# A change to a kernel

A Trainium2 kernel in raw Bass. Each change is traced through the code before it is run; then its result is given, and at the end why.

## The inputs

The reference program's inputs, by name, type and shape:

~~~text
x: float32 [8, 256, 512]
ctx_2048: float32 [8, 256, 512]
L0_attn_Wq: float32 [16, 512, 32]
L0_attn_bq: float32 [16, 32]
L0_attn_Wk: float32 [16, 512, 32]
L0_attn_bk: float32 [16, 32]
L0_attn_Wv: float32 [16, 512, 32]
L0_attn_bv: float32 [16, 32]
L0_attn_Wo: float32 [512, 512]
L0_attn_bo: float32 [512]
L0_xattn_ssm_kernel: float32 [32, 512]
L0_xattn_D: float32 [32]
L0_ffn_router_weight: float32 [8, 512]
L0_ffn_gate_up_proj: float32 [8, 704, 512]
L0_ffn_down_proj: float32 [8, 512, 352]
L0_ffn_sh_gate_w: float32 [1408, 512]
L0_ffn_sh_up_w: float32 [1408, 512]
L0_ffn_sh_down_w: float32 [512, 1408]
L0_ffn_shared_gate_w: float32 [1, 512]
L1_attn_Wq: float32 [512, 512]
L1_attn_bq: float32 [512]
L1_attn_Wk: float32 [512, 128]
L1_attn_bk: float32 [128]
L1_attn_Wv: float32 [512, 128]
L1_attn_bv: float32 [128]
L1_attn_Wo: float32 [512, 512]
L1_attn_bo: float32 [512]
L1_xattn_Wq: float32 [512, 512]
L1_xattn_bq: float32 [512]
L1_xattn_Wk: float32 [512, 512]
L1_xattn_bk: float32 [512]
L1_xattn_Wv: float32 [512, 512]
L1_xattn_bv: float32 [512]
L1_xattn_Wo: float32 [512, 512]
L1_xattn_bo: float32 [512]
L1_ffn_w_gate: float32 [2048, 512]
L1_ffn_w_up: float32 [2048, 512]
L1_ffn_w_down: float32 [512, 2048]
~~~

## The kernel

This version passes the check below. Parts that the changes do not touch are left out, as marked.

~~~python
from contextlib import ExitStack
import numpy as np
import concourse.bass as bass
from concourse import mybir
from concourse.alu_op_type import AluOpType as ALU
F32 = mybir.dt.float32
F32R = mybir.dt.float32r
BF16 = mybir.dt.bfloat16
I32 = mybir.dt.int32
F8 = mybir.dt.float8e4
ACT = mybir.ActivationFunctionType
AX_X = mybir.AxisListType.X
P = 128
B, T, D = 8, 256, 512
NT = T // P
KC = D // P
H, DH = 16, 32
HG = P // DH
NG = H // HG
# ... lines 20 to 29 left out
        self.eng, self.sem, self.it, self.n, self.k = eng, sem, it, per_iteration, 0
# ... lines 31 to 34 left out
    def after(self, k=None):
# ... lines 36 to 46 left out
    def sb(self, name, shape, dt):
        return self.ctx.enter_context(self.nc.sbuf_tensor(f"{self.tag}_{name}", shape, dt))
# ... lines 49 to 55 left out
def mm3(nc, out, lhs, rhs, first, last):
    nc.tensor.matmul(out, lhs[0], rhs[0], start=first, stop=False)
# ... lines 58 to 80 left out
def wait(eng, sem, count):
    if not isinstance(count, int) or count > 0:
        eng.wait_ge(sem, count)
def attention(nc, c, tag, kind, x_in, x_out, w):
    gqa, cross = kind == "gqa", kind == "cross"
    causal = not cross
    scale = 1.0 if gqa else DH ** -0.5
    out_scale = D ** -0.5 if gqa else 1.0
    KV = 4 * DH if gqa else D
    J = DH // 2
    with ExitStack() as ctx:
        room = Room(nc, ctx, tag)
        sb, sem = room.sb, room.sem
        names = ["wq", "wkv", "wo"] if gqa else ["wv", "wq", "wk", "wo"]
        width = {"wq": D, "wk": D, "wv": D, "wkv": 2 * KV, "wo": D}
# ... lines 96 to 98 left out
        if gqa:
            bq_row = sb("bq_row", [P, D], F32)
            bkv_row = sb("bkv_row", [P, 2 * KV], F32)
# ... lines 102 to 109 left out
        xT = (sb("xT_hi", [P, KC, T], F32R), sb("xT_lo", [P, KC, T], F32R))
        if cross:
            c_sb = sb("c_sb", [P, KC, T], F32)
            cT = (sb("cT_hi", [P, KC, T], F32R), sb("cT_lo", [P, KC, T], F32R))
        else:
            cT = xT
        qT = sb("qT", [P, KC, T], BF16 if gqa else F32)
        kT = sb("kT", [P, NG, T], BF16 if gqa else F32)
        if gqa:
            q_sb = sb("q_sb", [P, NT, D], F32)
            qc_sb = sb("qc_sb", [P, NT, D], F32)
            qs_sb = sb("qs_sb", [P, NT, D], F32)
            q16 = sb("q16", [P, NT, D], BF16)
            k_sb = sb("k_sb", [P, NT, KV], F32)
            kc_sb = sb("kc_sb", [P, NT, KV], F32)
            ks_sb = sb("ks_sb", [P, NT, KV], F32)
# ... lines 126 to 131 stand in the diff
        nmax = sb("nmax", [P, 2, 2, NT], F32)
        rowsum = sb("rowsum", [P, PB, 2, NT], F32)
        rsum = sb("rsum", [P, 2, 2, NT], F32)
        oT = (sb("oT_hi", [P, KC, T], F32R), sb("oT_lo", [P, KC, T], F32R))
        r_sb = sb("r_sb", [P, NT, D], F32)
        stats = sb("stats", [P, NT, 6], F32)
        mv = sb("mv", [P, NT, 2], F32)
        veps = sb("veps", [P, NT], F32)
        rstd = sb("rstd", [P, NT], F32)
# ... lines 141 to 143 left out
        ring_ps = room.ps("ring_ps", [P, 2, 512], F32)
# ... lines 145 to 152 left out
        turned, rotated = sem("turned"), sem("rotated")
        v_ready, v_last_ready = sem("v_ready"), sem("v_last_ready")
        s_full, max_ready, exp_ready = sem("s_full"), sem("max_ready"), sem("exp_ready")
        normed, o_hi = sem("normed"), sem("o_hi")
        ring_full, ring_done = sem("ring_full"), sem("ring_done")
        stats_ready, var_ready, rstd_ready = sem("stats_ready"), sem("var_ready"), sem("rstd_ready")
        y_ready, y_stored = sem("y_ready"), sem("y_stored")
        scaled_rope, inverted, mean_ready = sem("scaled_rope"), sem("inverted"), sem("mean_ready")
        spare = sem("spare")
        U = H // 2
        keys = [P if causal and tt == 0 else T for tt in range(NT)]
# ... lines 164 to 175 stand in the diff
        NEXT_X = 2
        class Round:
            def __init__(self, b, units=True, has_next=True, has_prev=True):
                self.b, self.units, self.has_next, self.has_prev = b, units, has_next, has_prev
                if units:
                    order = [j for n in range(U) for j in (JOBS_S[n], JOBS_T[n]) if j]
                    self.jobs = [j for j in order if (has_prev if j in PREV else has_next)]
                else:
                    self.jobs = FIRST if has_next else PREV
                n, p = len(FIRST), len(PREV)
                if not units and has_next:
                    self.base = 0
                elif not has_prev:
                    self.base = n
                elif units:
                    self.base = (b - 1) * (n + p) + 2 * n
                else:
                    self.base = (B - 2) * (n + p) + 2 * n + p
            def count(self, job):
                return self.base + self.jobs.index(job) + 1
            def count_before(self, job):
                if isinstance(self.b, int) and self.b <= 1:
                    before = FIRST if self.b == 0 else Round(0, has_prev=False).jobs
                else:
                    before = Round(2).jobs
                return self.base - len(before) + before.index(job) + 1
            def count_x(self, job):
                return (self.b + 1) * NEXT_X + job[1] + 1
            def bank(self, job):
                if self.units:
                    return job_ps[:, self.jobs.index(job) % 2, :], 1
                return s_ps[:, self.jobs.index(job) % 4, :], 3
        def rounds(eng, run):
            run(Round(-1, units=False, has_prev=False))
            run(Round(0, has_prev=False))
            run(Round(1))
            with eng.Fori(2, B - 2) as b:
                run(Round(b))
# ... lines 214 to 232 stand in the diff
            return ap[bass.ds(b, 1)].rearrange("o p t d -> (o p) t d")
        block = ctx.enter_context(nc.Block())
        @block.sync
        def _(sp):
            def load(b):
                sp.dma_start(x_sb[:, :, :], batch_of(x_rows, b)).then_inc(x_loaded, 16)
                if cross:
                    wait(sp, c_lo, b)
                    sp.dma_start(c_sb[:, :, :], w["ct"][bass.ds(b, 1)].rearrange("o (k p) t -> p (o k) t", p=P)).then_inc(c_loaded, 16)
            def run(r):
                if not r.units and r.has_next:
                    load(0)
                    for n, name in enumerate(names):
# ... lines 246 to 249 left out
                        if n == 0:
                            sp.dma_start(bo_row[:, :], row_of(w["bo"], D)).then_inc(small_in, 16)
                            if gqa:
                                sp.dma_start(bq_row[:, :], row_of(w["bq"], D)).then_inc(small_in, 16)
                                sp.dma_start(bkv_row[:, :], row_of(w["bkv"], 2 * KV)).then_inc(small_in, 16)
# ... lines 255 to 262 left out
                if r.has_next and not (isinstance(r.b, int) and r.b == B - 2):
                    sp.wait_ge(job_full, r.count(("X", 1)))
                    load(r.b + 2)
                if r.units:
                    wait(sp, xr_used, r.b)
                    sp.dma_start(xr_sb[:, :, :], batch_of(x_rows, r.b)).then_inc(xr_loaded, 16)
                if r.has_prev:
# ... lines 270 to 274 left out
        def _(pool):
            pool.wait_ge(small_in, 80 if gqa else 64)
            VG = KV // NG
            def run(r):
                b = r.b
                def normalise(u, b):
                    pool.wait_ge(inverted, b * U + u + 1)
# ... lines 282 to 287 left out
                def context_lo():
                    pool.wait_ge(c_hi, b + 2)
                    nc.gpsimd.tensor_tensor(cT[1][:, :, :], c_sb[:, :, :], cT[0][:, :, :].bitcast(F32),
                                            ALU.subtract).then_inc(c_lo, 1)
                def times_sin(what):
                    job, src, dst, heads = [(("Q", 1), q_sb, qs_sb, H), (("KV", 1), k_sb, ks_sb, NG)][what]
                    pool.wait_ge(job_done, r.count(job))
                    for t in range(NT):
                        x = src[:, t, :].rearrange("p (h r j) -> p h r j", r=2, j=J)
                        s = dst[:, t, :].rearrange("p (h r j) -> p h r j", r=2, j=J)
                        sn = sin[:, t:t + 1, :].to_broadcast([P, heads, J])
                        nc.gpsimd.tensor_tensor(s[:, :, 0, :], x[:, :, 1, :], sn, ALU.mult)
                        last = nc.gpsimd.tensor_tensor(s[:, :, 1, :], x[:, :, 0, :], sn, ALU.mult)
# ... lines 301 to 313 stand in the diff
                def residual():
                    pool.wait_ge(xr_loaded, 16 * b + 16)
                    for t in range(NT):
                        nc.gpsimd.tensor_tensor(xr_sb[:, t, :], xr_sb[:, t, :], bo_row[:, :], ALU.add).then_inc(xr_ready, 1)
                if not r.units:
                    if r.has_next:
                        if cross:
                            context_lo()
                        if gqa:
                            times_sin(0)
                            times_sin(1)
                    if r.has_prev:
                        normalise(U - 1, b - 1)
                        root()
                    return
                for u in range(U):
                    if u:
# ... lines 331 to 345 stand in the diff
                    if u == 7:
                        residual()
            rounds(pool, run)
        @block.tensor
        def _(pe):
            def run(r):
                b = r.b
                def transposed(out, t, src):
# ... lines 354 to 366 left out
                def turn16(out, src):
                    out = out.bitcast(BF16).rearrange("p (k t) -> p k t", t=T)
# ... lines 369 to 373 left out
                def weights(name):
                    if not r.units:
                        pe.wait_ge(w_lo, names.index(name) + 1)
                def do(job):
                    if job not in r.jobs:
                        return
                    what, i = job
                    out, held = r.bank(job)
                    wait(pe, job_done, r.count(job) - 1 - held)
                    if what in NEEDS and i < len(NEEDS[what]):
                        pe.wait_ge(job_done, r.count(NEEDS[what][i]))
                    if what == "X":
                        if i == 0:
                            pe.wait_ge(x_loaded, b * 16 + 32)
                        last = transposed(out, i, x_sb)
                    elif what == "V":
                        weights("wv")
                        if cross and i == 0:
                            pe.wait_ge(c_lo, b + 2)
                        last = project(out, "wv", cT, i)
                    elif what == "Q":
                        weights("wq")
                        last = project(out, "wq", xT, i)
                    elif what == "KV":
                        weights("wkv")
                        last = project(out[:, 0:2 * KV], "wkv", xT, i)
# ... lines 400 to 406 stand in the diff
                        if cross and i == 0:
                            pe.wait_ge(c_lo, b + 2)
                        project_t(out[:, 0:T], "wq", xT, i)
                        last = project_t(out[:, T:2 * T], "wk", cT, i)
                    elif what == "TQ":
                        pe.wait_ge(rotated, (b + 1) * 2 + 1)
                        last = turn16(out, q16[:, :, :])
                    elif what == "TK":
                        pe.wait_ge(rotated, (b + 1) * 2 + 2)
                        last = turn16(out, k16[:, :, :, :, :].rearrange("p t g h d -> p t (g h d)"))
                    last.then_inc(job_full, 1)
                def scores(u):
                    g = u // 2
                    if u == 0 and not r.has_prev:
                        pe.wait_ge(job_done, r.base)
                    if gqa and u == 0:
                        pe.wait_ge(job_done, r.count_before(("TK", 0)))
                    if not gqa and u % 2 == 0:
                        pe.wait_ge(job_done, r.count_before(("QK", g)))
                    wait(pe, exp_ready, b * U + u - 1)
                    for tt in range(NT):
                        for a in range(2):
                            q = 2 * (u % 2) + a
                            rows = slice(q * DH, (q + 1) * DH)
                            last = nc.tensor.matmul(s_ps[:, 2 * (u % 2) + a, place[tt]:place[tt] + keys[tt]],
                                                    qT[rows, g, tt * P:(tt + 1) * P], kT[rows, g, 0:keys[tt]],
                                                    start=tt == 0, stop=tt == NT - 1 and not causal)
                    if causal:
                        for a in range(2):
                            o = s_ps[:, 2 * (u % 2) + a, :].rearrange("p (c s) -> p c s", s=P)[:, 0:3:2, :]
                            last = nc.tensor.matmul(o, c.ident16[:, :], c.mask4[:, 0:2, P:2 * P], start=False, stop=True)
                    last.then_inc(s_full, 1)
# ... lines 439 to 470 stand in the diff
                    if r.has_next:
                        pe.wait_ge(w_lo, len(names))
# ... lines 473 to 481 stand in the diff
                    if r.has_prev or not turned_at(u)[1]:
                        turn(turned_at(u)[0], b - turned_at(u)[1])
                    if not early:
                        do(JOBS_T[u])
            rounds(pe, run)
        @block.scalar
        def _(act):
            def run(r):
                b = r.b
                def split_context():
                    act.wait_ge(c_loaded, b * 16 + 32)
                    wait(act, job_full, r.base)
                    nc.scalar.activation(cT[0][:, :, :], c_sb[:, :, :], ACT.Copy).then_inc(c_hi, 1)
                def split_x(job):
# ... lines 496 to 498 left out
                    ps, _ = r.bank(job)
# ... lines 500 to 502 left out
                def exponentials(u):
                    act.wait_ge(max_ready, b * U + u + 1)
# ... lines 505 to 511 left out
                if not r.units:
                    if r.has_next:
                        if cross:
                            split_context()
                        for n, name in enumerate(names):
                            act.wait_ge(w_in[n], 16)
                            nc.scalar.activation(W[name][0][:, :, :], stage[:, n % 2, :, 0:width[name]],
                                                 ACT.Copy).then_inc(w_hi, 1)
                            if n == 0:
                                split_x(("X", 0))
                                split_x(("X", 1))
                                act.wait_ge(small_in, 80 if gqa else 64)
                    return
# ... lines 525 to 533 stand in the diff
        @block.vector
        def _(dve):
            def run(r):
                b = r.b
                def empty(job):
                    if job not in r.jobs:
                        return
                    what, i = job
                    ps, _ = r.bank(job)
                    dve.wait_ge(job_full, r.count(job))
                    if what == "X":
                        dve.wait_ge(job_hi, r.count_x(job))
                        dst = [a[:, :, i * P:(i + 1) * P] for a in xT]
                        last = nc.vector.tensor_tensor(dst[1], ps.rearrange("p (k t) -> p k t", t=P),
                                                       dst[0].bitcast(F32), ALU.subtract)
                    elif what == "QK":
# ... lines 550 to 561 stand in the diff
                        last = nc.vector.tensor_copy(qT[:, :, :], ps.bitcast(BF16).rearrange("p (k t) -> p k t", t=T))
                    elif what == "TK":
                        last = nc.vector.tensor_copy(kT[:, :, :], ps.bitcast(BF16).rearrange("p (g t) -> p g t", t=T))
                    elif what == "Y":
                        if i == 0:
                            dve.wait_ge(xr_ready, b * NT)
                        last = nc.vector.tensor_tensor(r_sb[:, i, :], ps, xr_sb[:, i, :], ALU.add)
                    last.then_inc(job_done, 1)
                def times_cos(what):
                    dve.wait_ge(job_done, r.count([("Q", 1), ("KV", 1)][what]))
                    src, dst, heads = [(q_sb, qc_sb, H), (k_sb, kc_sb, NG)][what]
                    for t in range(NT):
                        x = src[:, t, :].rearrange("p (h j) -> p h j", j=J)
                        d = dst[:, t, :].rearrange("p (h j) -> p h j", j=J)
                        last = nc.vector.tensor_tensor(d, x, cos[:, t:t + 1, :].to_broadcast([P, 2 * heads, J]), ALU.mult)
                    last.then_inc(scaled_rope, 1)
                def rotate(what):
                    dve.wait_ge(turned, (b + 1) * 2 + what + 1)
                    dve.wait_ge(scaled_rope, (b + 1) * 2 + what + 1)
                    for t in range(NT):
                        for i, op in ((0, ALU.subtract), (1, ALU.add)):
                            if what == 0:
# ... lines 584 to 586 left out
                            else:
                                part = [a[:, t, :].rearrange("p (g r j) -> p g r j", r=2, j=J)[:, :, i, :].unsqueeze(2)
                                        .to_broadcast([P, NG, HG, J]) for a in (kc_sb, ks_sb)]
                                last = nc.vector.tensor_tensor(k16[:, t, :, :, i * J:(i + 1) * J], *part, op)
                    last.then_inc(rotated, 1)
                def row_max(u):
                    dve.wait_ge(s_full, b * U + u + 1)
                    banks = s_ps[:, 2 * (u % 2):2 * (u % 2) + 2, :]
                    if causal:
                        for tt in range(NT):
                            last = nc.vector.tensor_reduce(nmax[:, u % 2, :, tt:tt + 1], banks[:, :, place[tt]:place[tt] + keys[tt]],
                                                           AX_X, ALU.max, negate=True)
                    else:
                        last = nc.vector.tensor_reduce(nmax[:, u % 2, :, :], banks.rearrange("p a (t s) -> p a t s", s=T),
                                                       AX_X, ALU.max, negate=True)
                    last.then_inc(max_ready, 1)
                def invert(u, b):
                    dve.wait_ge(exp_ready, b * U + u + 1)
# ... lines 605 to 618 stand in the diff
                def layernorm(stage_of):
                    if not r.has_prev:
                        return
                    if stage_of == 0:
                        dve.wait_ge(job_done, r.count(("Y", NT - 1)))
                        for t in range(NT):
                            last = nc.vector.bn_stats(stats[:, t, :], r_sb[:, t, :])
                        last.then_inc(stats_ready, 1)
                    elif stage_of == 1:
                        dve.wait_ge(stats_ready, b)
                        dve.sem_inc(xr_used, 1)
                        for t in range(NT):
                            last = nc.vector.bn_aggr(mv[:, t, :], stats[:, t, :])
                        last.then_inc(mean_ready, 1)
                    elif stage_of == 2:
                        dve.wait_ge(mean_ready, b)
                        nc.vector.tensor_scalar(veps[:, :], mv[:, :, 1], LN_EPS, None, ALU.add).then_inc(var_ready, 1)
                    elif stage_of == 3:
                        dve.wait_ge(rstd_ready, b)
                        wait(dve, y_stored, 16 * b - 16)
                        for t in range(NT):
                            last = nc.vector.tensor_scalar(y_sb[:, t, :], r_sb[:, t, :], mv[:, t, 0:1], rstd[:, t:t + 1],
                                                           ALU.subtract, ALU.mult)
                        last.then_inc(y_ready, 1)
# ... lines 643 to 651 stand in the diff
                            dve.wait_ge(w_hi, n + 1)
                            nc.vector.tensor_tensor(W[name][1][:, :, :], stage[:, n % 2, :, 0:width[name]],
                                                    W[name][0][:, :, :].bitcast(F32), ALU.subtract).then_inc(w_lo, 1)
                            if n == 0:
                                empty(("X", 0))
                                empty(("X", 1))
                                dve.wait_ge(small_in, 80 if gqa else 64)
                    for job in r.jobs:
                        if job[0] != "X":
                            empty(job)
                        if job == ("Q", 1):
                            times_cos(0)
                        if job == ("KV", 1):
                            times_cos(1)
                            rotate(0)
                            rotate(1)
                    if r.has_prev:
                        for i in range(4):
# ... lines 670 to 683 stand in the diff
                        copy_turned(turned_at(u)[0], b - turned_at(u)[1])
                    if not (gqa and u == U - 1):
                        empty(JOBS_T[u])
# ... lines 687 to 700 stand in the diff
PAIRS = CW * (CW + 1) // 2
PAIR0 = [sum(CW - j for j in range(i)) for i in range(CW)]
PAD = P - 1
def convolution(nc, c, tag, x_in, x_out, kernels, gains, keys, sorted_x, sorted_y):
    with ExitStack() as outer:
        room = Room(nc, outer, tag)
        sb, sem = room.sb, room.sem
        x_sb = sb("x_sb", [P, B * NT, D], F32)
        qT = sb("qT", [P, LC, B, CH, CW], F32)
# ... lines 710 to 712 left out
        with ExitStack() as ctx:
# ... lines 714 to 717 left out
            turned, copied = room.sem("turned"), room.sem("copied")
# ... lines 719 to 730 left out
            def _(pe):
                for n in range(N):
# ... lines 733 to 737 left out
                    last.then_inc(turned, 1)
            @block.vector
            def _(dve):
                dve.sem_inc(copied, 2)
                with dve.Fori(0, N // 2) as i:
                    for u in range(2):
                        n = i * 2 + u
                        dve.wait_ge(turned, n + 1)
# ... lines 746 to 907 left out
        with ExitStack() as ctx:
# ... lines 909 to 919 left out
            copied, turned = sem("copied"), sem("turned")
# ... lines 921 to 939 left out
            def _(act):
                act.sem_inc(turned, 2)
                with act.Fori(0, N // 2) as i:
                    for u in range(2):
                        n = i * 2 + u
                        act.wait_ge(turned, n + 1)
# ... lines 946 to 949 left out
            def _(pe):
                with pe.Fori(0, N // 2) as i:
                    for u in range(2):
# ... lines 953 to 957 left out
                        last.then_inc(turned, 1)
# ... lines 959 to 965 left out
            def _(dve):
                dve.sem_inc(summed, 2)
                dve.sem_inc(y_ready, 2)
                def statistics(i, u):
                    n = i * 2 + u
                    dve.wait_ge(turned, n + 3)
# ... lines 972 to 999 left out
E = 8
# ... lines 1001 to 1004 left out
TOKENS = B * T
UNITS = 2 * TOKENS // ROWS + E - 1
SORTED = (UNITS + 1 + TOKENS // ROWS) * ROWS
TILES = TOKENS // P
class Mlp:
    def __init__(self, nc, room, c, chunks):
        self.nc, self.c, self.F = nc, c, chunks
        sb, ps, sem = room.sb, room.ps, room.sem
# ... lines 1013 to 1020 left out
        self.x_in, self.turned = sem("x_in"), sem("turned")
# ... lines 1022 to 1027 left out
        last = f - 3 if f >= 3 else max(x for x in range(self.F) if x % 3 == f) - self.F
        eng.wait_ge(sem, s * self.F + last + 1 + 3)
    def turn(self, pe, s):
        pe.wait_ge(self.x_in, s * 16 + 16)
        pe.wait_ge(self.xT_lo, s + 1)
        for t in range(UT):
            for k in range(KC):
                last = self.nc.tensor.transpose(self.t_ps[:, k, t * P:(t + 1) * P], self.x_sb[:, t, k * P:(k + 1) * P],
                                                self.c.ident[:, :])
        last.then_inc(self.turned, 1)
# ... lines 1038 to 1058 left out
    def split_x_hi(self, act, s):
        act.wait_ge(self.turned, s + 1)
# ... lines 1061 to 1084 left out
        sb, sem = room.sb, room.sem
# ... lines 1086 to 1150 left out
def moe(nc, c, tag, x_in, x_out, w, sorted_x, sorted_y, shared_sum, mx_weights, mx_quantised):
    with ExitStack() as outer:
# ... lines 1153 to 1160 left out
        with ExitStack() as ctx:
# ... lines 1162 to 1168 left out
            index = sb("index", [P, TILES, 8], mybir.dt.uint32)
            best = sb("best", [P, 2, TILES], F32)
            iota = sb("iota", [P, E], F32)
            before = sb("before", [P, P], BF16)
# ... lines 1173 to 1179 left out
            units = sb("units", [P, E], F32)
            first = sb("first", [P, E], F32)
# ... lines 1182 to 1187 left out
            turned, copied, scored, kept = sem("turned"), sem("copied"), sem("scored"), sem("kept")
# ... lines 1189 to 1192 left out
            def _(sp):
                sp.dma_start(router[:, :, :], w["router"].rearrange("p (k e) -> p k e", k=KC)).then_inc(router_in, 16)
                with sp.Fori(0, TILES // 2) as i:
                    for u in range(2):
                        n = i * 2 + u
                        sp.wait_ge(turned, n + 1)
# ... lines 1199 to 1209 left out
            def _(act):
                act.sem_inc(turned, 2)
                act.sem_inc(copied, 2)
                with act.Fori(0, TILES // 2) as i:
                    for u in range(2):
                        n = i * 2 + u
                        act.wait_ge(turned, n + 3)
# ... lines 1217 to 1221 left out
            def _(pe):
                pe.sem_inc(scored, 2)
                pe.wait_ge(router_in, 16)
                def turn(i, u):
                    n = i * 2 + u
                    pe.wait_ge(x_loaded[u], i * 16 + 16)
                    pe.wait_ge(copied, n + 1)
                    for k in range(KC):
                        last = nc.tensor.transpose(t_ps[:, u, k, :], x_sb[:, u, k * P:(k + 1) * P], c.ident[:, :])
                    last.then_inc(turned, 1)
# ... lines 1232 to 1239 left out
                turn(0, 0)
                with pe.Fori(0, TILES // 2 - 1) as i:
                    for u in range(2):
                        turn(i + u, 1 - u)
                        score(i, u)
                turn(TILES // 2 - 1, 1)
# ... lines 1246 to 1257 left out
            def _(dve):
# ... lines 1259 to 1274 left out
                for n in range(TILES):
                    last = nc.vector.max_index(index[:, n, :], top[:, n, :], logits[:, n, 0:E])
                step(last)
                wide = [P, TILES, E]
                for a in range(2):
                    last = nc.vector.tensor_copy(best[:, a, :], index[:, :, a])
# ... lines 1281 to 1296 left out
                step(nc.vector.tensor_scalar(units[:, :], count_i[:, :], 1.0, None, ALU.max))
                step(nc.vector.memset(first[:, 0:1], 0.0))
                for e in range(1, E):
                    step(nc.vector.tensor_tensor(first[:, e:e + 1], first[:, e - 1:e], units[:, e - 1:e], ALU.add))
                nc.vector.tensor_copy(table[:, 0:E], units[:, :])
                nc.vector.tensor_copy(table[:, E:2 * E], first[:, :])
                begin = first[:, :].rearrange("p (o e) -> p o e", o=1).to_broadcast(wide)
# ... lines 1304 to 1309 left out
        with ExitStack() as ctx:
# ... lines 1311 to 1333 left out
            def _(sp):
                def load(s):
                    sp.wait_ge(m.turned, s)
# ... lines 1337 to 1363 left out
                sp.wait_ge(m.turned, NU)
# ... lines 1365 to 1400 left out
            def _(pe):
                m.turn(pe, 0)
                with pe.Fori(0, NU) as s:
# ... lines 1404 to 1408 left out
                    m.turn(pe, s + 1)
# ... lines 1410 to 1478 left out
        with ExitStack() as ctx:
# ... lines 1480 to 1512 left out
            def _(sp):
                def load(s):
                    sp.wait_ge(m.turned, s)
# ... lines 1516 to 1559 left out
            def _(pe):
                m.turn(pe, 0)
                def unit(s, u):
                    for f in range(EC):
                        m.up(pe, s, f, wu[u])
                    m.turn(pe, s + 1)
                    for f in range(EC):
                        m.down(pe, s, f, wd[u])
                def end_expert(units):
                    pe.wait_ge(m.h_used, units * EC + 3)
# ... lines 1570 to 1732 left out
def mx_ffn(nc, c, tag, x_in, x_out, weights):
# ... lines 1734 to 1736 left out
    with ExitStack() as outer:
        wT = Room(nc, outer, tag).sb("wT", [P, NW, KC, P], BF16)
        with ExitStack() as ctx:
# ... lines 1740 to 1745 left out
            turned = sem("turned")
# ... lines 1747 to 1753 left out
            def _(sp):
# ... lines 1755 to 1758 left out
                with sp.Fori(1, STEPS // R) as i:
                    for u in range(R):
                        sp.wait_ge(turned, i * R + u - R + 1)
# ... lines 1762 to 1764 left out
            def _(pe):
                pe.sem_inc(copied[0], 1)
                pe.sem_inc(copied[1], 1)
                with pe.Fori(0, STEPS // R) as i:
                    for u in range(R):
# ... lines 1770 to 1775 left out
                        last.then_inc(turned, 1)
# ... lines 1777 to 1779 left out
            def _(act):
                with act.Fori(0, STEPS // 2) as i:
                    act.wait_ge(turned, i * 2 + 1)
# ... lines 1783 to 1785 left out
            def _(dve):
                with dve.Fori(0, STEPS // 2) as i:
                    dve.wait_ge(turned, i * 2 + 2)
                    nc.vector.tensor_scalar(*into_wT(i * 2 + 1, 1), 1.0, None, ALU.mult).then_inc(copied[1], 1)
        with ExitStack() as ctx:
# ... lines 1791 to 1888 left out
            def _(pe):
                def turn_x(n, u):
                    pe.wait_ge(x_quant, n + 3)
                    pe.wait_ge(x_copied, n + 1)
                    wait(pe, i_copied, (n - 1) * NJ + 2)
# ... lines 1894 to 1924 left out
                def steps(n, u, before, after):
                    for j in range(NJ):
# ... lines 1927 to 1931 left out
                        elif before:
# ... lines 1933 to 1949 left out
            def _(act):
# ... lines 1951 to 1966 left out
                def steps(n, u, before, after):
                    for j in range(NJ):
# ... lines 1969 to 1973 left out
                        elif before:
# ... lines 1975 to 1986 left out
            def _(dve):
# ... lines 1988 to 2016 left out
                def rescale_chunk(n, j):
                    wait(dve, i_copied, n * NJ + j - 1)
                    dve.sem_inc(idle, 1)
                    rescale(j % 2, i_step, n * NJ + j, iq[:, j, :], i_quant)
                def rescale_x(n):
                    wait(dve, x_turned, n)
# ... lines 2023 to 2119 left out
def attention_layout(kind, a):
# ... lines 2121 to 2124 left out
    if kind == "cross":
        w = {f"w{n}": a[f"L1_xattn_W{n}"].T for n in "qkvo"}
        w |= {f"b{n}": a[f"L1_xattn_b{n}"] for n in "qkvo"}
        return w | {"ct": np.transpose(a["ctx_2048"], (0, 2, 1))}
    def halves(v, heads):
        v = v.reshape(v.shape[:-1] + (heads, DH // 2, 2))
        return np.swapaxes(v, -1, -2).reshape(v.shape[:-3] + (heads * DH,))
    freqs = (10000.0 ** -(np.arange(0, D, 2, dtype=np.float32) / np.float32(D))).astype(np.float32)[:DH // 2]
    angles = np.outer(np.arange(T, dtype=np.float32), freqs)
    return {
        "wq": halves(a["L1_attn_Wq"], H), "bq": halves(a["L1_attn_bq"], H),
        "wkv": np.concatenate([halves(a["L1_attn_Wk"], NG), a["L1_attn_Wv"]], 1),
        "bkv": np.concatenate([halves(a["L1_attn_bk"], NG), a["L1_attn_bv"]]),
# ... lines 2138 to 2140 left out
def build(nc, dram, out):
    with ExitStack() as ctx:
# ... lines 2143 to 2153 left out
        attention(nc, c, "gqa", "gqa", x[3], x[4], part("gqa_"))
        attention(nc, c, "cross", "cross", x[4], x[5], part("cross_"))
        mx_ffn(nc, c, "mx", x[5], x[6], mx_quantised)
def kernel(**inputs):
# ... lines 2158 to 2161 left out
    for prefix, laid_out in (("mha_", attention_layout("mha", a)), ("conv_", convolution_layout(a)),
                             ("moe_", moe_layout(a)), ("gqa_", attention_layout("gqa", a)),
                             ("cross_", attention_layout("cross", a)), ("mx_", mx_layout(a))):
# ... lines 2165 to 2172 left out
    return r.results[0]["out_y"].reshape(B, T, D)
~~~

## The check

Each version is built for the chip and then run in the instruction-level simulator with its race detector on. The run must end, and the outputs must be finite and agree with the reference within bounds. A version can fail by a data race, a semaphore race, a deadlock, NaN or inf, wrong values, a read of memory that it has not written, or a refusal by the build. The simulator fills memory that was never written with NaN and refuses most reads of bytes that still belong to an earlier tile.

## Change 1, to the kernel above

~~~diff
--- before.py
+++ after.py
@@ -126,6 +126,7 @@
             k16 = sb("k16", [P, NT, NG, HG, DH], BF16)
         v_new = sb("v_new", [P, NT, KV], F32)
         v_sb = sb("v_sb", [P, NT, KV], F32)
+        v_last = sb("v_last", [P, NT, KV // NG], F32)
         PB = 4
         p_sb = sb("p_sb", [P, PB, 2, NT, T], F32)
         pT_sb = sb("pT_sb", [P, 2, HG, 512], F32)
@@ -164,12 +165,14 @@
         place = [0, keys[0]]
         S_COLS = sum(keys)
         if gqa:
-            JOBS_S = [("X", 0), ("Q", 0), ("Q", 1), ("Y", 0), ("KV", 0), ("KV", 1), None, ("TQ", 0)]
-            JOBS_T = [("X", 1), None, None, ("Y", 1), None, None, None, ("TK", 0)]
+            JOBS_S = [("X", 0), ("Q", 0), ("Q", 1), ("KV", 1), ("Y", 0), ("Y", 1), None, ("TQ", 0)]
+            JOBS_T = [("X", 1), None, ("KV", 0), None, None, None, None, ("TK", 0)]
+            Y_STEP = 5
             FIRST = [("X", 0), ("X", 1), ("Q", 0), ("Q", 1), ("KV", 0), ("KV", 1), ("TQ", 0), ("TK", 0)]
         else:
-            JOBS_S = [("X", 0), None, ("QK", 0), ("Y", 0), ("QK", 1), ("V", 0), ("QK", 2), ("V", 1)]
-            JOBS_T = [("X", 1), None, None, ("Y", 1), None, None, None, ("QK", 3)]
+            JOBS_S = [("X", 0), None, ("V", 0), ("QK", 1), ("Y", 0), ("QK", 2), ("V", 1), None]
+            JOBS_T = [("X", 1), ("QK", 0), None, None, ("Y", 1), None, None, ("QK", 3)]
+            Y_STEP = 4
             FIRST = [("X", 0), ("X", 1), ("V", 0), ("V", 1), ("QK", 0), ("QK", 1), ("QK", 2), ("QK", 3)]
         NEEDS = {"V": [("X", 0), ("X", 1)], "QK": [("X", 1)], "Q": [("X", 1)], "KV": [("X", 1)]}
         PREV = [("Y", 0), ("Y", 1)]
@@ -214,19 +217,25 @@
             run(Round(B - 2))
             run(Round(B - 1, has_next=False))
             run(Round(B, units=False, has_next=False))
-        ring = []
+        ring = [("turned", 1, 0), ("turned", 1, 1)]
         for g in range(NG):
-            ring += [("turned", u, a) for u in (2 * g, 2 * g + 1) for a in range(2)] + [("out", g, 0)]
+            ring += [("turned", (2 * g + 2) % U, a) for a in range(2)] + [("out", g, 0)]
+            if g < NG - 1:
+                ring += [("turned", 2 * g + 3, a) for a in range(2)]
         RING = len(ring)
         assert RING % 2 == 0
+        BEFORE = 3
+        def ring_at(what, n, a, b):
+            i = ring.index((what, n, a)) + BEFORE - (RING if what == "turned" and n == 0 else 0)
+            return b * RING + i, i % 2
         blocks = [(s, tt) for s in range(NT) for tt in range(NT) if s * P < keys[tt]]
         PT_COLS = len(blocks) * P
         def turned_at(u):
             return (u - 2, 0) if u >= 2 else (U + u - 2, 1)
         def out_at(u):
-            if u % 2:
+            if u % 2 == 0:
                 return None
-            return (u // 2 - 2, 0) if u >= 4 else (NG + u // 2 - 2, 1)
+            return (u // 2 - 2, 0) if u >= 5 else (NG + u // 2 - 2, 1)
         x_rows = x_in.rearrange("(b t p) d -> b p t d", p=P, t=NT)
         y_rows = x_out.rearrange("(b t p) d -> b p t d", p=P, t=NT)
         def batch_of(ap, b):
@@ -301,13 +310,18 @@
                     last.then_inc(turned, 1)
                 def take_values():
                     pool.wait_ge(job_done, r.count_before(("KV", 1) if gqa else ("V", 1)))
-                    wait(pool, ring_full, (b - 1) * RING + ring.index(("out", NG - 2, 0)) + 1)
+                    if r.has_prev:
+                        pool.wait_ge(ring_full, ring_at("out", NG - 2, 0, b - 1)[0] + 1)
+                    wait(pool, v_last_ready, b)
                     pool.sem_inc(spare, 1)
                     nc.gpsimd.tensor_copy(v_sb[:, :, 0:KV - VG], v_new[:, :, 0:KV - VG]).then_inc(v_ready, 1)
+                    nc.gpsimd.tensor_copy(v_last[:, :, :], v_new[:, :, KV - VG:KV]).then_inc(v_ready, 1)
                 def take_last_values():
-                    wait(pool, ring_full, b * RING)
+                    if r.has_prev:
+                        pool.wait_ge(ring_full, ring_at("out", NG - 1, 0, b - 1)[0] + 1)
+                    pool.wait_ge(v_ready, 2 * b + 2)
                     pool.sem_inc(spare, 1)
-                    nc.gpsimd.tensor_copy(v_sb[:, :, KV - VG:KV], v_new[:, :, KV - VG:KV]).then_inc(v_last_ready, 1)
+                    nc.gpsimd.tensor_copy(v_sb[:, :, KV - VG:KV], v_last[:, :, :]).then_inc(v_last_ready, 1)
                 def root():
                     pool.wait_ge(var_ready, b)
                     nc.gpsimd.tensor_tensor(rstd[:, :], veps[:, :], c.half[:, 0:NT], ALU.pow).then_inc(rstd_ready, 1)
@@ -331,15 +345,15 @@
                         normalise(u - 1, b)
                     elif r.has_prev:
                         normalise(U - 1, b - 1)
+                    if u == 0 and cross and r.has_next:
+                        context_lo()
                     if u == 1:
                         take_values()
-                        if cross and r.has_next:
-                            context_lo()
                     if u == 3:
                         take_last_values()
                     if gqa and r.has_next and u == 3:
                         times_sin(0)
-                    if gqa and r.has_next and u == 6:
+                    if gqa and r.has_next and u == 4:
                         times_sin(1)
                     if u == 6 and r.has_prev:
                         root()
@@ -400,7 +414,7 @@
                     elif what == "Y":
                         weights("wo")
                         if i == 0:
-                            pe.wait_ge(ring_done, b * RING)
+                            pe.wait_ge(ring_done, ring_at("out", NG - 1, 0, b - 1)[0] + 1)
                         last = project(out, "wo", oT, i)
                     elif what == "QK":
                         weights("wk")
@@ -439,32 +453,35 @@
                 def turn(u, b):
                     pe.wait_ge(normed, b * U + u + 1)
                     for a in range(2):
-                        at = ring.index(("turned", u, a))
-                        wait(pe, ring_done, b * RING + at - 1)
+                        at, bank = ring_at("turned", u, a, b)
+                        wait(pe, ring_done, at - 1)
                         for j, (s, tt) in enumerate(blocks):
-                            last = nc.tensor.transpose(ring_ps[:, at % 2, j * P:(j + 1) * P],
+                            last = nc.tensor.transpose(ring_ps[:, bank, j * P:(j + 1) * P],
                                                        p_sb[:, u % PB, a, tt, s * P:(s + 1) * P], c.ident[:, :])
                         last.then_inc(ring_full, 1)
                 def values(g, b):
-                    if g in (0, NG - 1):
-                        pe.wait_ge(v_ready if g == 0 else v_last_ready, b + 1)
-                    at = ring.index(("out", g, 0))
-                    wait(pe, ring_done, b * RING + at)
+                    if g == 0:
+                        pe.wait_ge(v_ready, 2 * b + 1)
+                    if g == NG - 1:
+                        pe.wait_ge(v_last_ready, b + 1)
+                    at, bank = ring_at("out", g, 0, b)
+                    pe.wait_ge(ring_done, at - 1)
                     for s in range(NT):
                         first = next(tt for tt in range(NT) if s * P < keys[tt])
                         j = blocks.index((s, first))
                         n = (NT - first) * P
                         for h in range(HG):
                             v0 = g * DH if gqa else (g * HG + h) * DH
-                            last = nc.tensor.matmul(ring_ps[h * DH:(h + 1) * DH, at % 2, first * P:T],
+                            last = nc.tensor.matmul(ring_ps[h * DH:(h + 1) * DH, bank, first * P:T],
                                                     v_sb[:, s, v0:v0 + DH], pT_sb[:, g % 2, h, j * P:j * P + n],
                                                     start=s == 0, stop=s == NT - 1)
                     last.then_inc(ring_full, 1)
                 if not r.units:
                     if r.has_prev:
+                        turn(U - 2, b - 1)
                         values(NG - 2, b - 1)
-                        turn(U - 2, b - 1)
                         turn(U - 1, b - 1)
+                        pe.sem_inc(ring_full, 2)
                         values(NG - 1, b - 1)
                     for job in r.jobs:
                         do(job)
@@ -473,9 +490,11 @@
                     return
                 for u in range(U):
                     scores(u)
-                    do(JOBS_S[u])
                     if out_at(u) and (r.has_prev or not out_at(u)[1]):
                         values(out_at(u)[0], b - out_at(u)[1])
+                    elif out_at(u) == (NG - 1, 1):
+                        pe.sem_inc(ring_full, 1)
+                    do(JOBS_S[u])
                     early = gqa and u == U - 1
                     if early:
                         do(JOBS_T[u])
@@ -525,9 +544,9 @@
                 for u in range(U):
                     if u == 0:
                         split_x(("X", 0))
-                        if cross and r.has_next:
-                            split_context()
                     exponentials(u)
+                    if u == 0 and cross and r.has_next:
+                        split_context()
                     if u == 0:
                         split_x(("X", 1))
             rounds(act, run)
@@ -550,12 +569,12 @@
                         nc.vector.tensor_scalar(qT[:, i, :], ps[:, 0:T], bq_col[:, i:i + 1], scale, ALU.add, ALU.mult)
                         last = nc.vector.tensor_scalar(kT[:, i, :], ps[:, T:2 * T], bk_col[:, i:i + 1], None, ALU.add)
                     elif what == "V":
-                        wait(dve, v_last_ready, b + 1)
+                        wait(dve, v_ready, 2 * b + 2)
                         last = nc.vector.tensor_tensor(v_new[:, i, :], ps, bv_row[:, :], ALU.add)
                     elif what == "Q":
                         last = nc.vector.tensor_tensor(q_sb[:, i, :], ps, bq_row[:, :], ALU.add)
                     elif what == "KV":
-                        wait(dve, v_last_ready, b + 1)
+                        wait(dve, v_ready, 2 * b + 2)
                         for dst, n in ((k_sb, slice(0, KV)), (v_new, slice(KV, 2 * KV))):
                             last = nc.vector.tensor_tensor(dst[:, i, :], ps[:, n], bkv_row[:, n], ALU.add)
                     elif what == "TQ":
@@ -605,14 +624,14 @@
                     nc.vector.reciprocal(rsum[:, u % 2, :, :], rowsum[:, u % PB, :, :]).then_inc(inverted, 1)
                 def copy_turned(u, b):
                     for a in range(2):
-                        at = ring.index(("turned", u, a))
-                        dve.wait_ge(ring_full, b * RING + at + 1)
+                        at, bank = ring_at("turned", u, a, b)
+                        dve.wait_ge(ring_full, at + 1)
                         nc.vector.tensor_copy(pT_sb[:, u // 2 % 2, 2 * (u % 2) + a, 0:PT_COLS],
-                                              ring_ps[:, at % 2, 0:PT_COLS]).then_inc(ring_done, 1)
+                                              ring_ps[:, bank, 0:PT_COLS]).then_inc(ring_done, 1)
                 def split_out(g, b):
-                    at = ring.index(("out", g, 0))
-                    dve.wait_ge(ring_full, b * RING + at + 1)
-                    o = ring_ps[:, at % 2, 0:T]
+                    at, bank = ring_at("out", g, 0, b)
+                    dve.wait_ge(ring_full, at + 1)
+                    o = ring_ps[:, bank, 0:T]
                     nc.vector.tensor_copy(oT[0][:, g, :], o).then_inc(o_hi, 1)
                     dve.wait_ge(o_hi, b * NG + g + 1)
                     nc.vector.tensor_tensor(oT[1][:, g, :], o, oT[0][:, g, :].bitcast(F32), ALU.subtract).then_inc(ring_done, 1)
@@ -643,9 +662,10 @@
                 if not r.units:
                     if r.has_prev:
                         invert(U - 1, b - 1)
+                        copy_turned(U - 2, b - 1)
                         split_out(NG - 2, b - 1)
-                        copy_turned(U - 2, b - 1)
                         copy_turned(U - 1, b - 1)
+                        dve.sem_inc(ring_done, 2)
                         split_out(NG - 1, b - 1)
                     if r.has_next:
                         for n, name in enumerate(names):
@@ -670,14 +690,16 @@
                             layernorm(i)
                     return
                 for u in range(U):
-                    row_max(u)
                     if u:
                         invert(u - 1, b)
                     elif r.has_prev:
                         invert(U - 1, b - 1)
-                    empty(JOBS_S[u])
+                    row_max(u)
                     if out_at(u) and (r.has_prev or not out_at(u)[1]):
                         split_out(out_at(u)[0], b - out_at(u)[1])
+                    elif out_at(u) == (NG - 1, 1):
+                        dve.sem_inc(ring_done, 1)
+                    empty(JOBS_S[u])
                     if gqa and u == U - 1:
                         empty(JOBS_T[u])
                     if r.has_prev or not turned_at(u)[1]:
@@ -687,14 +709,19 @@
                     if gqa and r.has_next:
                         if u == 2:
                             times_cos(0)
-                        elif u == 4:
+                        elif u == 3:
+                            times_cos(1)
+                        elif u == 5:
                             rotate(0)
-                        elif u == 5:
-                            times_cos(1)
                         elif u == 6:
                             rotate(1)
-                    if u >= 4:
-                        layernorm(u - 4)
+                    if u == Y_STEP:
+                        layernorm(0)
+                    elif u == 6:
+                        layernorm(1)
+                        layernorm(2)
+                    elif u == 7:
+                        layernorm(3)
             rounds(dve, run)
 LC = D // P
 CH, CW = 32, 8
~~~

### Trace

1. The diff, in order.
 - New SBUF buffer `v_last` [P, NT, KV // NG], F32.
 - `JOBS_S` and `JOBS_T` are reordered for both variants, which moves the counts and, in mha and cross, the banks of some jobs. `Y_STEP` is new.
 - `ring` is reordered. `BEFORE = 3` and `ring_at` give the position and the bank in `ring_ps`. `out_at` now answers at odd u.
 - `take_values` and `take_last_values`: new `ring_full` waits, `v_ready` incremented twice per round, the last head group staged through `v_last`.
 - Pool: `context_lo` moves to u=0, `times_sin(1)` to u=4.
 - PE: the `Y` job waits on `ring_done` by `ring_at`; `turn` and `values` use `ring_at`; `sem_inc(ring_full, ...)` stands in for missing slots; `values` moves before `do(JOBS_S[u])`.
 - ACT: `split_context` moves after `exponentials(0)`.
 - DVE: the `V`/`KV` wait becomes `v_ready`; the copies use `ring_at`; `sem_inc(ring_done, ...)` is added; `invert` comes before `row_max`; `split_out` before `empty(JOBS_S[u])`; the rope and layernorm steps shift.

2. Ring positions. H=16 and HG=4 give U=8, NG=4. The list is T1 T1 T2 T2 out0 T3 T3 T4 T4 out1 T5 T5 T6 T6 out2 T7 T7 T0 T0 out3, so RING=20. `ring_at` for b=0 gives T0: 0,1; T1: 3,4; T2: 5,6; out0: 7; T3: 8,9; T4: 10,11; out1: 12; T5: 13,14; T6: 15,16; out2: 17; T7: 18,19; out3: 22. T0 of b=1 takes 20,21. Position 2 belongs to out3 of batch -1.

3. Does PE issue in that order? `out_at` gives u=1: out2(b-1), u=3: out3(b-1), u=5: out0(b), u=7: out1(b). `turned_at` gives T6, T7 of b-1 at u=0,1 and T0 to T5 of b at u=2 to 7. A middle round issues T6, out2, T7, T0, out3, T1, T2, out0, T3, T4, out1, T5, which is the list. DVE follows the same order. In round 0 the missing position 2 is filled by the `elif out_at(u) == (NG - 1, 1)` increments at u=3. In the epilogue positions 20,21 are filled by `sem_inc(..., 2)`. The totals close.

4. Are the fill-in increments ordered with the tracked work? In the epilogue DVE runs `copy_turned(U - 1, b - 1)`, then `dve.sem_inc(ring_done, 2)`, with no wait on its own copies between. PE's `values(NG - 1, b - 1)` waits for `at - 1`, 21 relative to the batch. After out2 the count is 18. T7's first copy makes 19, and an early +2 makes 21 while T7's second copy may still be writing `pT_sb[:, 1, 3, ...]`, which `values` reads at h=3. The Trainium skill's PSUM page says an increment on a sequencer-only instruction is not a completion signal. Whether `sem_inc` lowers to that class is not shown by the printed lines, so this stays a possible fault. The PE counterpart after `turn(U - 1, b - 1)` has the same shape: T7's second wait is for 20, and 18+2 reaches it.

5. Values buffers. Pool increments `v_ready` twice per batch, so both copies of batch b are done at 2b+2. DVE waits 2b+2 before it overwrites `v_new` in round b; at b=-1 that is 0 and is skipped. PE's group 0 waits 2b+1, which covers the first copy into `v_sb`. `take_last_values` waits 2b+2 before it reads `v_last`, so the bytes are written. The next overwrite of `v_last` waits `v_last_ready` >= b. `v_sb`'s early columns wait for out2(b-1) and its last columns for out3(b-1), both issued by PE at u=1 and u=3, where Pool waits for them. No cycle there: `values(NG-1, b-1)` reads the old last group before the release. This part closes.

6. Y's source. `wait_ge(ring_done, ring_at("out", NG - 1, 0, b - 1)[0] + 1)` for Y0 is (b-1)*20+23, met after `split_out(3, b-1)` on DVE at u=3. Y0 is at S[4] in both variants, so all four chunks of `oT` hold batch b-1. The write-to-read side closes.

7. The reverse side: can `oT` be overwritten while Y still reads it? `split_out(0, b)` runs on DVE at u=5:
 `nc.vector.tensor_copy(oT[0][:, g, :], o)`.
 It writes chunk 0 for all T tokens, and its only wait is `ring_full` >= at+1, that is, that `values(0, b)` finished.
 Non-gqa: `JOBS_T[4] = ("Y", 1)`. PE issues Y1 at u=4, before `values(0, b)` at u=5. Matmuls complete in program order by the TensorE page, so the increment from out0 implies that Y1 has read `oT`. Closed for mha and cross.

8. The same for gqa: `JOBS_S = [X0, Q0, Q1, KV1, Y0, Y1, None, TQ0]`, so Y1 is at S[5]. With the hunk that moved `values` up, PE at u=5 of round b>=1 runs:
 `scores(5)`; `values(0, b)`, incrementing `ring_full`; `do(("Y", 1))`, which is `project(out, "wo", oT, 1)`; `turn(3, b)`.
 DVE at u=5 runs `invert(4, b)`, `row_max(5)`, `split_out(0, b)`, and only then `empty(("Y", 1))`.
 Take b=1. PE finishes `values(0, 1)` at position 27, so `ring_full` reaches 28. DVE's wait for 28 passes and it writes chunk 0 of `oT_hi`, then of `oT_lo`. PE meanwhile issues Y1, which must read tokens 128 to 255 of every k chunk of `oT` for batch 0. The read follows the increment that released the write.

9. Does another wait order them? Y1 waits `job_done` >= count - 1 - held. With held=1 that is the job before Y0, namely KV1, emptied by DVE at u=3. The extra `ring_done` wait is only for i == 0. `NEEDS` has no entry for Y. On DVE's side `split_out` waits `ring_full` and its own `o_hi`; the job_full wait for Y1 comes after it in `empty`. Nothing puts Y1's read before the write. The body of `project` is left out, but the output projection contracts D through `oT`'s KC chunks, so chunk 0 is among its reads. In the version before, Y1 was at T[3] and out0 came at u=4, so PE order protected it. The question does not close: it is a race on `oT`, with batch b's chunk 0 liable to enter batch b-1's second token tile.

10. Remaining places. gqa `times_cos(0)` at u=2 follows Q1 at S[2]. KV0 at T[2] and KV1 at S[3] precede `times_cos(1)` at u=3. `rotate(0)` at u=5 needs Pool's `times_sin(0)` from u=3, and `rotate(1)` at u=6 needs `times_sin(1)` from u=4, both earlier. Layernorm: `Y_STEP` 5 in gqa and 4 otherwise follow Y1's `empty`. Stages 1 and 2 at u=6 feed Pool's `root` at u=6, and stage 3 at u=7 consumes it. No cycle is seen. `v_last` adds at most 1 KiB per partition in the non-gqa variant (2 * 128 * 4 bytes), small.

11. Weighing. The `oT` conflict in the gqa stage has no ordering edge on any schedule and recurs in each full round from b=1. The fill-in increments are met earlier, in the mha stage, and could be reported as a semaphore race, but that depends on how `sem_inc` is treated. Ranked by certainty, the forecast is a data race: PE's Y1 read of `oT` against DVE's `split_out(0, b)` write.

Verdict before the run: it fails with a data race (chance of passing: 4 in 100).

### Result

The version failed with a semaphore race.

~~~text
SemaphoreRace: DVE (I-2632) waits for semaphore $127 mha_ring_full >= 1, which can be met by PE (I-728) (incremented it to 1) and also by PE (I-739) (incremented it to 3): on hardware the wait may pass after either.
~~~

## Trying a fix

In round 0 of mha, PE runs turn(0, 0) at u=2, whose a=0 transposes raise mha_ring_full to 1 and whose a=1 transposes raise it to 2. At u=3 `pe.sem_inc(ring_full, 1)` makes 3 with no wait on those transposes. DVE's wait for 1 in copy_turned can therefore be met by I-739 instead of I-728. The fill-in increments set this off; step 4 suspected only the epilogue pair. The ring_done fill-ins have the same slip. A repair must put each of the four after its engine's own counted work: count 2 in round 0, batch base plus 20 in the epilogue. Steps 8 and 9 also hold: gqa Y1 at S[5] follows values(0, b). T[4] puts its read of oT first.

~~~diff
--- before.py
+++ after.py
@@ -166,6 +166,6 @@
         S_COLS = sum(keys)
         if gqa:
-            JOBS_S = [("X", 0), ("Q", 0), ("Q", 1), ("KV", 1), ("Y", 0), ("Y", 1), None, ("TQ", 0)]
-            JOBS_T = [("X", 1), None, ("KV", 0), None, None, None, None, ("TK", 0)]
+            JOBS_S = [("X", 0), ("Q", 0), ("Q", 1), ("KV", 1), ("Y", 0), None, None, ("TQ", 0)]
+            JOBS_T = [("X", 1), None, ("KV", 0), None, ("Y", 1), None, None, ("TK", 0)]
             Y_STEP = 5
             FIRST = [("X", 0), ("X", 1), ("Q", 0), ("Q", 1), ("KV", 0), ("KV", 1), ("TQ", 0), ("TK", 0)]
@@ -482,4 +482,5 @@
                         values(NG - 2, b - 1)
                         turn(U - 1, b - 1)
+                        pe.wait_ge(ring_full, ring_at("out", NG - 1, 0, b - 1)[0] - 2)
                         pe.sem_inc(ring_full, 2)
                         values(NG - 1, b - 1)
@@ -494,4 +495,5 @@
                         values(out_at(u)[0], b - out_at(u)[1])
                     elif out_at(u) == (NG - 1, 1):
+                        pe.wait_ge(ring_full, ring_at("out", NG - 1, 0, b - 1)[0])
                         pe.sem_inc(ring_full, 1)
                     do(JOBS_S[u])
@@ -666,4 +668,5 @@
                         split_out(NG - 2, b - 1)
                         copy_turned(U - 1, b - 1)
+                        dve.wait_ge(ring_done, ring_at("out", NG - 1, 0, b - 1)[0] - 2)
                         dve.sem_inc(ring_done, 2)
                         split_out(NG - 1, b - 1)
@@ -699,4 +702,5 @@
                         split_out(out_at(u)[0], b - out_at(u)[1])
                     elif out_at(u) == (NG - 1, 1):
+                        dve.wait_ge(ring_done, ring_at("out", NG - 1, 0, b - 1)[0])
                         dve.sem_inc(ring_done, 1)
                     empty(JOBS_S[u])
~~~

Each fill-in increment now comes after every increment that an earlier wait counted, and each new wait asks for a count that its own engine has already issued, so no cycle arises. Moving Y1 to T[4] leaves the job order, banks and counts unchanged and puts its reads ahead of out0. The remaining risks are a wait in the left-out lines that relies on the old order and the SBUF room for v_last. A pass is likely. Chance of passing: 82 in 100.

The patched version passed the check.

The run confirms that the four waits put the fill-in increments in order; the patched version was not run on a chip. The patch cures the fault. The word "must" before it was too strict: in round 0, a fill-in ordered after the waits that do not count it would be safe too. With the patch, PE and DVE wait at each fill-in until their own earlier ring work is complete. It also gives up gqa's `("Y", 1)` at `JOBS_S[5]`. No run tested that hunk alone and the body of `project` is left out, so the `oT` race is argued from the code, not proven.

## Why change 1 failed

The rule that decides the case concerns a wait for at least a count. An increment that it did not count, and that could meet it in place of a counted one, is safe only when it is ordered after the wait or after the increments that it counted. The Trainium skill's PSUM page gives the reason here: sem ops run on the sequencer, which waits for earlier instructions to be dispatched, not completed.

Before the change the ring had no skipped positions, so the printed `ring_full` increments all came from transposes and matmuls, which complete in issue order.

A chip could be harmed too: an early increment lets DVE copy `ring_ps` while the transposes are in flight, giving stale data or a bank collision (not run).

The trace in hindsight. Step 3 ended its look at the round 0 filler with "The totals close." The sum is right, but the step did not ask whether `pe.sem_inc(ring_full, 1)` can land before T0's transposes complete.

Step 4 raised that question only for the epilogue's `sem_inc(..., 2)`, and its counts there are right. It then left the fault "possible" because the class of `sem_inc` was not shown. The PSUM page that it cited names sem ops as sequencer instructions, so the point could be settled.

Step 11 placed these increments in the earlier mha stage, yet ranked the later gqa race first. The forecast therefore named a data race in gqa, while the run stopped earlier, in mha, with a semaphore race.

Steps 7 to 9 appear sound: in gqa, Y1 follows `values(0, b)` on PE. The failing run stopped in mha and did not show it. The patched version has `("Y", 1)` in `JOBS_T` at u=4, before `values(0, b)` at u=5, so its pass does not show that race either.

To carry over. When a change fills skipped ring positions with bare semaphore increments, check, for every wait that does not count such an increment, that the increment is ordered after the wait or after the increments that the wait counted, in the first round as well as the last; a correct total does not show this.
